# A change to a kernel

A Trainium2 kernel in Tile for eight cores. Each change is traced through the code before it is run; then its result is given, and at the end why.

## The inputs

From the reference program:

~~~python
kernel_name = 'mk_seq_preln_d1_jaxref_r4_345135'
~~~

The reference program's inputs, by name, type and shape, before any split over the cores:

~~~text
L0_attn_x: bfloat16 [1, 2048, 512]
L0_attn_ln1_g: bfloat16 [512]
L0_attn_ln1_b: bfloat16 [512]
L0_attn_ln2_g: bfloat16 [512]
L0_attn_ln2_b: bfloat16 [512]
L0_attn_tm_g: bfloat16 [512]
L0_attn_tm_b: bfloat16 [512]
L0_attn_time_decay: bfloat16 [512]
L0_attn_time_first: bfloat16 [512]
L0_attn_Wk: bfloat16 [512, 512]
L0_attn_Wv: bfloat16 [512, 512]
L0_attn_Wr: bfloat16 [512, 512]
L0_attn_Wo: bfloat16 [512, 512]
L0_attn_bo: bfloat16 [512]
L0_attn_cm_g: bfloat16 [512]
L0_attn_cm_b: bfloat16 [512]
L0_attn_Wck: bfloat16 [512, 2048]
L0_attn_Wcv: bfloat16 [2048, 512]
L0_attn_Wcr: bfloat16 [512, 512]
L0_ffn_gate_w: bfloat16 [512, 32]
L0_ffn_e_bias: bfloat16 [32]
L0_ffn_Wu: bfloat16 [32, 512, 256]
L0_ffn_Wd: bfloat16 [32, 256, 512]
L0_ffn_Wsu: bfloat16 [512, 1024]
L0_ffn_Wsd: bfloat16 [1024, 512]
~~~

## The kernel

This version passes the check below. Lines that stand in the diff are not repeated here, as marked.

~~~python
import concourse.bass as bass
import concourse.tile as tile
from concourse import mybir
BF = mybir.dt.bfloat16
F32 = mybir.dt.float32
I32 = mybir.dt.int32
U32 = mybir.dt.uint32
AF = mybir.ActivationFunctionType
OP = mybir.AluOpType
AX = mybir.AxisListType
GROUPS = [list(range(8))]
def input_shard_spec():
    return {"L0_attn_x": (None, ("core_a", "core_b", "hbm"), None)}
def kernel(tc, ins, outs):
    nc = tc.nc
# ... lines 16 to 22 stand in the diff
            def gate(ins_list, after):
                for d in ins_list:
                    tc.add_manual_dep(
                        d.ins,
                        after.ins.name,
                        mybir.DependencyInfo(mybir.DependencyClass.Sync, mybir.DependencyReason.DATA),
                        reason="keep the DMA queues short around an exchange",
                    )
# ... lines 31 to 37 stand in the diff
                return v, eng.dma_start(out=v[:], in_=ins[name][None, :].broadcast_to([128, n]))
            def wload(name, kk, n, pat="(p k) n -> p k n", pieces=1):
                w = W.tile([128, kk, n], BF, name="w_" + name)
                src = ins[name].rearrange(pat, k=kk)
                ds = []
                for i in range(pieces):
                    s = slice(i * kk // pieces, (i + 1) * kk // pieces)
                    ds.append(nc.sync.dma_start(out=w[:, s, :], in_=src[:, s, :]))
                return w, ds
            nc.sync.dma_start(out=x[:, 0, :], in_=xsrc[:, 0, :])
            for i in range(6):
                nc.scalar.dma_start(out=vb[:, i, :], in_=ins[vec_names[i]].rearrange("(p k) -> p k", k=4))
            nc.sync.dma_start(out=x[:, 1, :], in_=xsrc[:, 1, :])
            g1, _ = bvec("ln1_g", nc.sync)
            b1, _ = bvec("ln1_b", nc.sync)
# ... lines 53 to 58 stand in the diff
            g2, _ = bvec("ln2_g", nc.sync)
            b2, _ = bvec("ln2_b", nc.sync)
            wcr, _ = wload("Wcr", 4, 512)
            wck, d_ck = wload("Wck", 4, 2048, pieces=2)
            wcv, d_cv = wload("Wcv", 16, 512, pat="(k p) n -> p k n", pieces=2)
            gw, d_gw = wload("gate_w", 4, 32)
            ebias, d_eb = bvec("e_bias", nc.sync, 32)
            wsu, d_su = wload("Wsu", 4, 1024)
            wsd, d_sd = wload("Wsd", 8, 512, pat="(k p) n -> p k n")
# ... lines 68 to 75 stand in the diff
            hal2 = A.tile([128, 9, 4], F32, name="hal2")
            nc.vector.memset(hal1[:], 0.0)
            nc.vector.memset(hal2[:], 0.0)
            vev = A.tile([128, 8, 8], F32, name="vev")
            pid = nc.vector.partition_id()
            tl_i = W.tile([128, 256], I32, name="tl_i")
            nc.gpsimd.iota(tl_i[:], pattern=[[-1, 2], [-2, 128]], base=255, channel_multiplier=0)
            cf_i = W.tile([128, 8], I32, name="cf_i")
            nc.gpsimd.iota(cf_i[:], pattern=[[-256, 8]], base=7 * 256, channel_multiplier=0)
            ident = W.tile([128, 128], F32, name="ident")
            nc.gpsimd.memset(ident[:], 0.0)
            nc.gpsimd.affine_select(
                out=ident[:], in_=ident[:], compare_op=OP.not_equal, fill=1.0, base=0, pattern=[[-1, 128]], channel_multiplier=1
            )
            iot_i = W.tile([128, 32], I32, name="iot_i")
            nc.gpsimd.iota(iot_i[:], pattern=[[1, 32]], base=0, channel_multiplier=0)
            iot = W.tile([128, 32], F32, name="iot")
# ... lines 93 to 104 stand in the diff
                nc.vector.bn_stats(out=st[:], in_=src)
                nc.vector.bn_aggr(out=mv[:], in_=st[:])
                n = len(eps)
                ve = M.tile([128, n], F32, name="ve" + nm)
                rs = M.tile([128, n], F32, name="rs" + nm)
                for i, (sc, ep) in enumerate(eps):
                    nc.vector.tensor_scalar(
                        out=ve[:, i : i + 1], in0=mv[:, 1:2], scalar1=sc, scalar2=ep, op0=OP.mult, op1=OP.add
# ... lines 113 to 139 stand in the diff
                    (recv,) = cc.sems
                    inc = cc.remote_dma_broadcast_einops(dst, src, remote_sem=recv, repeat="R p f -> S p R f")
                    cc.wait_inc(recv, inc, acquire=[dst])
            def alternate(*gens):
                gens = list(gens)
                while gens:
                    for g in list(gens):
                        try:
                            next(g)
                        except StopIteration:
                            gens.remove(g)
            a = [A.tile([128, 512], F32, name=f"a{t}") for t in range(2)]
            xlnT = [A.tile([128, 4, 132], F32, name=f"xlnT{t}") for t in range(2)]
# ... lines 153 to 159 stand in the diff
            st0 = [None, None]
            def ln1(t):
                mv, rs = st0[t] = stats(x[:, t, :], [(1.0 + 1e-12, 1e-17), (1.0, 1e-5)], "0")
                yield
                t0 = M.tile([128, 512], F32, name="af")
                nc.vector.scalar_tensor_tensor(
# ... lines 166 to 173 stand in the diff
                        nc.scalar.activation(out=fac[:, :, h], in_=cf_i[:], func=AF.Exp, scale=td[:, h : h + 1])
                yield
                x1 = M.tile([128, 512], F32, name="big")
                nc.vector.scalar_tensor_tensor(out=x1[:], in0=t0[:], scalar=rs[:, 0:1], in1=b1[:], op0=OP.mult, op1=OP.add)
# ... lines 178 to 185 stand in the diff
                if t == 1:
# ... lines 187 to 193 stand in the diff
                n = 0
                for src in (hi, lo):
                    for k in range(4):
                        nc.tensor.matmul(ps[:], src[:, k, off : off + 128], w[:, k, :], start=n == 0, stop=n == 7)
                        n += 1
            mhi = [A.tile([128, 4, 128], BF, name=f"mhi{t}") for t in range(2)]
            mlo = [A.tile([128, 4, 128], BF, name=f"mlo{t}") for t in range(2)]
            r = [A.tile([128, 512], F32, name=f"r{t}") for t in range(2)]
            vpart = A.tile([128, 2, 4], F32, name="vpart")
            def mix(t):
                mixT = M.tile([128, 4, 128], F32, name="mixT")
                prev = xlnT[0][:, :, 1:129] if t == 1 else xlnT[1][:, :, 0:128]
                for k in range(4):
                    t0 = M.tile([128, 128], F32, name="mx", bufs=4)
                    nc.scalar.activation(out=t0[:], in_=xlnT[t][:, k, 1:129], func=AF.Copy, scale=tf[:, k : k + 1])
                    nc.vector.scalar_tensor_tensor(
                        out=mixT[:, k, :], in0=prev[:, k, :], scalar=omtf[:, k : k + 1], in1=t0[:], op0=OP.mult, op1=OP.add
                    )
                nc.scalar.activation(out=mhi[t][:], in_=mixT[:], func=AF.Copy)
                return mixT
# ... lines 214 to 220 stand in the diff
                        for k in range(4):
                            nc.tensor.matmul(ps[:, h, :], wv[:, k, h::4], src[:, k, :], start=n == 0, stop=n == 7)
                            n += 1
                return ps
            def vred(t, ps):
                for h in range(4):
                    junk = M.tile([128, 128], F32, name="junk")
                    nc.vector.scalar_tensor_tensor(
                        out=junk[:],
                        in0=ps[:, h, :],
                        scalar=1.0,
                        in1=decT[:, h, t * 128 : (t + 1) * 128],
                        op0=OP.mult,
                        op1=OP.mult,
# ... lines 235 to 251 stand in the diff
            rmm(0)
            for t in range(2):
                nc.gpsimd.tensor_scalar(
                    out=a[t][:], in0=x[:, t, :], scalar1=st0[t][0][:, 0:1], scalar2=st0[t][1][:, 1:2], op0=OP.subtract, op1=OP.mult
                )
            vsc = A.tile([128, 8, 2, 4], F32, name="vsc")
            vev4 = vev[:].rearrange("p c (t h) -> p c t h", t=2)
            g_vev = nc.vector.tensor_mul(out=vsc[:], in0=vev4, in1=fac[:, :, None, :].broadcast_to([128, 8, 2, 4]))
            gate(gate2, g_vev)
            vmix = A.tile([128, 4], F32, name="vmix")
            nc.vector.tensor_reduce(out=vmix[:], in_=vsc[:].rearrange("p c t h -> p h (c t)"), op=OP.add, axis=AX.X)
# ... lines 263 to 269 stand in the diff
                    nc.tensor.matmul(
                        vo[:], vB[:, j, h : h + 1].broadcast_to([128, 128]), wo[:, h, :], start=False, stop=j == 1 and h == 3
                    )
            xx2 = x2 = [A.tile([128, 512], F32, name=f"x2{t}") for t in range(2)]
            chi = [A.tile([128, 4, 132], BF, name=f"chi{t}") for t in range(2)]
            clo = [A.tile([128, 4, 132], BF, name=f"clo{t}") for t in range(2)]
            rc = [A.tile([128, 512], F32, name=f"r{t}") for t in range(2)]
            khi = [A.tile([128, 16, 128], BF, name=f"khi{t}") for t in range(2)]
# ... lines 278 to 284 stand in the diff
                nc.vector.tensor_mul(out=r[t][:], in0=r[t][:], in1=vo[:])
                nc.vector.tensor_add(out=x2[t][:], in0=r[t][:], in1=a[t][:])
                mv2, rs2 = stats(x2[t][:], [(1.0, 1e-12)], "2")
                t0 = M.tile([128, 512], F32, name="af")
# ... lines 289 to 302 stand in the diff
                if t == 1:
                    nc.vector.tensor_copy(out=last2[:], in_=xcT[:, :, 127])
                nc.vector.tensor_copy(out=chi[t][:, :, 2:130], in_=xcT[:])
                nc.vector.tensor_sub(out=clo[t][:, :, 2:130], in0=xcT[:], in1=chi[t][:, :, 2:130])
                if t == 0:
# ... lines 308 to 314 stand in the diff
                        for s in (chi[src], clo[src]):
                            for k in range(4):
                                nc.tensor.matmul(
                                    ps[:, j * 128 : (j + 1) * 128],
                                    wck[:, k, ii * 128 : (ii + 1) * 128],
                                    s[:, k, off : off + 128],
                                    start=n == 0,
                                    stop=n == 7,
                                )
                                n += 1
                    rl = M.tile([128, 512], F32, name="af")
                    nc.scalar.activation(out=rl[:], in_=ps[:], func=AF.Relu)
                    sq = M.tile([128, 512], F32, name="big")
                    nc.vector.tensor_mul(out=sq[:], in0=rl[:], in1=rl[:])
                    sl = slice(ig * 4, ig * 4 + 4)
                    sq4 = sq[:].rearrange("p (i t) -> p i t", i=4)
                    nc.scalar.activation(out=khi[src][:, sl, :], in_=sq4, func=AF.Copy)
                    nc.vector.tensor_sub(out=klo[src][:, sl, :], in0=sq4, in1=khi[src][:, sl, :])
                    yield
            def vcmm(src, nm, part, ps=None):
                if ps is None:
                    ps = PS.tile([128, 512], F32, name=nm)
                for ii in range(part * 8, part * 8 + 8):
# ... lines 338 to 388 stand in the diff
                nc.vector.tensor_add(out=sfc[:], in0=sc[:], in1=ebias[:])
                m8 = M.tile([128, 4, 8], F32, name="m8")
                gs = M.tile([128, 8], F32, name="gs")
                nc.vector.memset(gs[:], -3.0e38)
# ... lines 393 to 426 stand in the diff
                            nc.tensor.matmul(
                                ps[:, j * 128 : (j + 1) * 128],
                                wsu[:, k, ii * 128 : (ii + 1) * 128],
                                hhi[:, k, t, :],
                                start=k == 0,
                                stop=k == 3,
                            )
                    rl = M.tile([128, 512], BF, name="rle")
                    nc.scalar.activation(out=rl[:], in_=ps[:], func=AF.Relu)
                    nc.vector.tensor_mul(
                        out=sact[t][:, ig * 4 : ig * 4 + 4, :].rearrange("p i t -> p (i t)"), in0=rl[:], in1=rl[:]
                    )
            acc = [None, None]
            def shared_down(t):
                acc[t] = PS.tile([128, 512], F32, name=f"acc{t}")
                for ii in range(8):
                    nc.tensor.matmul(acc[t][:], sact[t][:, ii, :], wsd[:, ii, :], start=ii == 0, stop=False)
            for _ in kcmm(1, 1):
                pass
            vc1 = vcmm(0, "acc1", 0)
            vcmm(0, "acc1", 1, vc1)
            m1 = moe_in(1, vc1)
# ... lines 449 to 516 stand in the diff
            for t in range(2):
                nc.vector.tensor_add(out=om[:, t, :], in0=acc[t][:], in1=X1[t][:])
                broadcast(oall[:, t], om[:, t, :])
                nc.sync.dma_start(out=osrc[:, :, t, :], in_=oall[:, t])
~~~

## The check

Each version is built for the chip and then run in the instruction-level simulator with its race detector on. The run must end, and the outputs must be finite and agree with the reference within bounds. A version can fail by a data race, a semaphore race, a deadlock, NaN or inf, wrong values, a read of memory that it has not written, or a refusal by the build. The simulator fills memory that was never written with NaN and refuses most reads of bytes that still belong to an earlier tile. Tile gives a tile its slot at its first write; tiles of one tag take their slots in the order in which the code first writes them, while other ready work may be reordered; a deadlock over slots is found when the kernel is built.

## Change 1, to the kernel above

~~~diff
--- before.py
+++ after.py
@@ -16,7 +16,7 @@
     ins = {k.replace("L0_attn_", "").replace("L0_ffn_", ""): v for k, v in ins.items()}
     out = outs[0]
     with tc.sbuf_pool(name="wts", bufs=1) as W, tc.sbuf_pool(name="act", bufs=1) as A, tc.sbuf_pool(
-        name="exp", bufs=10
+        name="exp", bufs=9
     ) as E, tc.sbuf_pool(name="tmp", bufs=2) as M, tc.psum_pool(name="ps", bufs=1) as PS:
         ET = mybir.EngineType
         with tc.manual_schedule(engines={ET.PE, ET.DVE, ET.Activation, ET.Pool}):
@@ -31,7 +31,8 @@
             x = A.tile([128, 2, 512], BF, name="x")
             xsrc = ins["x"][0].rearrange("(p t) n -> p t n", t=2)
             vb = W.tile([128, 6, 4], BF, name="vb")
-            vec = W.tile([128, 6, 4], F32, name="vec")
+            vec = W.tile([128, 4, 4], F32, name="vec")
+            vecc = W.tile([128, 2, 4], F32, name="vecc")
             vec_names = ["time_decay", "tm_g", "tm_b", "time_first", "cm_g", "cm_b"]
             def bvec(name, eng, n=512):
                 v = W.tile([128, n], BF, name="b_" + name)
@@ -53,6 +54,10 @@
             wv, _ = wload("Wv", 4, 512)
             wr, _ = wload("Wr", 4, 512)
             wo, _ = wload("Wo", 4, 512)
+            mhalf = W.tile([128, 1], F32, name="mhalf")
+            nc.vector.memset(mhalf[:], -0.5)
+            tab = W.tile([128, 1], F32, name="tab")
+            nc.scalar.activation(out=tab[:], in_=mhalf[:], func=AF.Exp)
             bo = W.tile([128, 512], BF, name="bo")
             nc.vector.memset(bo[:], 0.0)
             nc.sync.dma_start(out=bo[0:1, :], in_=ins["bo"][None, :])
@@ -68,8 +73,6 @@
             gate2 = d_ck[1:] + d_cv + d_gw + [d_eb] + d_su + d_sd
             warm = W.tile([128, 512], BF, name="warm")
             nc.vector.memset(warm[:], 0.0)
-            mhalf = W.tile([128, 1], F32, name="mhalf")
-            nc.vector.memset(mhalf[:], -0.5)
             ones = W.tile([128, 128], BF, name="ones")
             nc.vector.memset(ones[:], 1.0)
             hal1 = A.tile([128, 9, 4], F32, name="hal1")
@@ -93,12 +96,26 @@
             nc.gpsimd.tensor_copy(out=iot[:], in_=iot_i[:])
             identb = W.tile([128, 128], BF, name="identb")
             nc.gpsimd.tensor_copy(out=identb[:], in_=ident[:])
-            cbT = A.tile([128, 2, 128], BF, name="cbT")
-            nc.gpsimd.memset(cbT[:], 0.0)
+            phalf = W.tile([128, 1], F32, name="phalf")
+            nc.vector.memset(phalf[:], 0.5)
+            def late_consts():
+                nc.gpsimd.tensor_copy(out=vecc[:], in_=vb[:, 4:6, :])
+                tri = W.tile([128, 128], BF, name="tri")
+                nc.gpsimd.memset(tri[:], 1.0)
+                nc.gpsimd.affine_select(
+                    out=tri[:], in_=tri[:], compare_op=OP.is_ge, fill=0.0, base=0, pattern=[[1, 128]], channel_multiplier=-1
+                )
+                io_i = W.tile([128, 256], I32, name="io_i")
+                nc.gpsimd.iota(io_i[:], pattern=[[1, 256]], base=1, channel_multiplier=0)
+                slots = W.tile([128, 256], BF, name="slots")
+                nc.gpsimd.tensor_copy(out=slots[:], in_=io_i[:])
+                return tri, slots
             wps = PS.tile([128, 512], F32, name="acc0")
-            def keep_warm(n):
-                for _ in range(n):
-                    nc.tensor.matmul(wps[:], warm[:, 0:128], warm[:], start=True, stop=True)
+            def keep_warm(n, dst=None):
+                for i in range(n):
+                    nc.tensor.matmul(wps[:] if dst is None else dst[i], warm[:, 0:128], warm[:], start=True, stop=True)
+            init_y = PS.tile([128, 4, 256], F32, name="yT")
+            init_c = PS.tile([128, 512], F32, name="cbb")
             def stats(src, eps, nm):
                 st = M.tile([128, 6], F32, name="st" + nm)
                 mv = M.tile([128, 2], F32, name="mv" + nm)
@@ -113,27 +130,27 @@
                     )
                 nc.gpsimd.tensor_tensor(out=rs[:], in0=ve[:], in1=mhalf[:].broadcast_to([128, n]), op=OP.pow)
                 return mv, rs
-            def normalize(dst, src, mv, rs, nm, on_act):
-                if on_act:
-                    r_ = M.tile([128, 1], F32, name="nm" + nm)
-                    nc.vector.tensor_scalar(out=r_[:], in0=mv[:, 0:1], scalar1=rs, scalar2=-1.0, op0=OP.mult, op1=OP.mult)
-                    nc.scalar.activation(out=dst, in_=src, func=AF.Identity, scale=rs, bias=r_[:])
+            def normalize(dst, src, mv, rs):
+                nc.vector.tensor_scalar(out=dst, in0=src, scalar1=mv[:, 0:1], scalar2=rs, op0=OP.subtract, op1=OP.mult)
+            def transpose(src, wide):
+                if wide:
+                    ps = PS.tile([128, 4, 256], F32, name="yT")
+                    tp = [ps[:, k, 0:128] for k in range(4)]
                 else:
-                    nc.vector.tensor_scalar(out=dst, in0=src, scalar1=mv[:, 0:1], scalar2=rs, op0=OP.subtract, op1=OP.mult)
-            def transpose(src):
-                ps = PS.tile([128, 4, 128], F32, name="mm", bufs=5)
+                    ps = [PS.tile([128, 2, 128], F32, name="mm", bufs=3) for _ in range(2)]
+                    tp = [ps[k // 2][:, k % 2, :] for k in range(4)]
                 for k in range(4):
-                    nc.tensor.transpose(ps[:, k, :], src[:, k::4], ident[:])
-                return ps
+                    nc.tensor.transpose(tp[k], src[:, k::4], ident[:])
+                return ps, tp
             def affine_cols(dst, src, g, b):
                 for k in range(4):
-                    if k % 2 == 0:
+                    if k < 2:
                         nc.scalar.activation(
-                            out=dst[:, k, :], in_=src[:, k, :], func=AF.Identity, scale=g[:, k : k + 1], bias=b[:, k : k + 1]
+                            out=dst[:, k, :], in_=src[k], func=AF.Identity, scale=g[:, k : k + 1], bias=b[:, k : k + 1]
                         )
                     else:
                         nc.vector.tensor_scalar(
-                            out=dst[:, k, :], in0=src[:, k, :], scalar1=g[:, k : k + 1], scalar2=b[:, k : k + 1], op0=OP.mult, op1=OP.add
+                            out=dst[:, k, :], in0=src[k], scalar1=g[:, k : k + 1], scalar2=b[:, k : k + 1], op0=OP.mult, op1=OP.add
                         )
             def broadcast(dst, src):
                 with tc.collective(replica_groups=GROUPS, shared_outs=[dst], sems=1) as cc:
@@ -153,7 +170,8 @@
             xhi = [A.tile([128, 4, 128], BF, name=f"xhi{t}") for t in range(2)]
             xlo = [A.tile([128, 4, 128], BF, name=f"xlo{t}") for t in range(2)]
             last1 = A.tile([128, 4], F32, name="last1")
-            td, tmg, tmb, tf, cmg, cmb = [vec[:, i, :] for i in range(6)]
+            td, tmg, tmb, tf = [vec[:, i, :] for i in range(4)]
+            cmg, cmb = vecc[:, 0, :], vecc[:, 1, :]
             decT = W.tile([128, 4, 256], F32, name="decT")
             fac = W.tile([128, 8, 4], F32, name="fac")
             omtf = W.tile([128, 4], F32, name="omtf")
@@ -166,8 +184,9 @@
                     out=t0[:], in0=x[:, t, :], scalar=mv[:, 0:1], in1=g1[:], op0=OP.subtract, op1=OP.mult
                 )
                 if t == 1:
-                    nc.vector.tensor_copy(out=vec[:], in_=vb[:])
-                    nc.vector.tensor_scalar(out=omtf[:], in0=tf, scalar1=-1.0, scalar2=1.0, op0=OP.mult, op1=OP.add)
+                    nc.gpsimd.tensor_copy(out=vec[:, 0, :], in_=vb[:, 0, :])
+                    nc.gpsimd.tensor_copy(out=vec[:, 1:4, :], in_=vb[:, 1:4, :])
+                    nc.gpsimd.tensor_scalar(out=omtf[:], in0=tf, scalar1=-1.0, scalar2=1.0, op0=OP.mult, op1=OP.add)
                     for h in range(4):
                         nc.scalar.activation(out=decT[:, h, :], in_=tl_i[:], func=AF.Exp, scale=td[:, h : h + 1])
                     for h in range(4):
@@ -178,8 +197,8 @@
                 mv1, rs1 = stats(x1[:], [(1.0, 1e-12)], "1")
                 yield
                 xn = M.tile([128, 512], F32, name="xn")
-                normalize(xn[:], x1[:], mv1, rs1[:], "1", t == 0)
-                tp = transpose(xn)
+                normalize(xn[:], x1[:], mv1, rs1[:])
+                _, tp = transpose(xn, t == 1)
                 keep_warm(2)
                 yield
                 affine_cols(xlnT[t][:, :, 1:129], tp, tmg, tmb)
@@ -187,7 +206,9 @@
                     nc.vector.tensor_copy(out=last1[:], in_=xlnT[1][:, :, 128])
                 nc.vector.tensor_copy(out=xhi[t][:], in_=xlnT[t][:, :, 1:129])
                 nc.vector.tensor_sub(out=xlo[t][:], in0=xlnT[t][:, :, 1:129], in1=xhi[t][:])
-            keep_warm(26)
+            keep_warm(2, [init_y[:, 0:2, :].rearrange("p a b -> p (a b)"), init_y[:, 2:4, :].rearrange("p a b -> p (a b)")])
+            keep_warm(1, [init_c[:]])
+            keep_warm(25)
             alternate(ln1(0), ln1(1))
             broadcast(hal1[:, 1:9, :], last1[:])
             def mm_tok(ps, hi, lo, w, off=0):
@@ -214,7 +235,7 @@
             def mixlo(t, mixT):
                 nc.vector.tensor_sub(out=mlo[t][:], in0=mixT[:], in1=mhi[t][:])
             def vmm(t):
-                ps = PS.tile([128, 4, 128], F32, name="mm", bufs=5)
+                ps = PS.tile([128, 4, 128], F32, name="mm", bufs=3)
                 for h in range(4):
                     n = 0
                     for src in (xhi[t], xlo[t]):
@@ -235,17 +256,18 @@
                         accum_out=vpart[:, t, h : h + 1],
                     )
             def rmm(t):
-                ps = PS.tile([128, 512], F32, name="mm", bufs=5)
+                ps = PS.tile([128, 512], F32, name="mm", bufs=3)
                 mm_tok(ps, mhi[t], mlo[t], wr)
                 nc.scalar.activation(out=r[t][:], in_=ps[:], func=AF.Sigmoid)
             vps0 = vmm(0)
+            vps1 = vmm(1)
+            vred(0, vps0)
             m1 = mix(1)
-            vps1 = vmm(1)
-            mixlo(1, m1)
-            vred(0, vps0)
-            rmm(1)
             vred(1, vps1)
             broadcast(vev[:], vpart[:].rearrange("p t h -> p (t h)"))
+            tri, slots = late_consts()
+            mixlo(1, m1)
+            rmm(1)
             nc.vector.tensor_copy(out=xlnT[1][:, :, 0], in_=hal1[:, bass.ds(pid, 1), :].rearrange("p o k -> p (o k)"))
             m0 = mix(0)
             mixlo(0, m0)
@@ -263,7 +285,7 @@
             vB = A.tile([128, 2, 4], BF, name="vB")
             nc.vector.tensor_copy(out=vB[:, 0], in_=vmix[:])
             nc.vector.tensor_sub(out=vB[:, 1], in0=vmix[:], in1=vB[:, 0])
-            vo = PS.tile([128, 512], F32, name="mm", bufs=5)
+            vo = PS.tile([128, 512], F32, name="mm", bufs=3)
             nc.tensor.matmul(vo[:], ones[:], bo[:], start=True, stop=False)
             for j in range(2):
                 for h in range(4):
@@ -278,7 +300,7 @@
             klo = [A.tile([128, 16, 128], BF, name=f"klo{t}") for t in range(2)]
             last2 = A.tile([128, 4], F32, name="last2")
             def rcmm(t):
-                ps = PS.tile([128, 512], F32, name="mm", bufs=5)
+                ps = PS.tile([128, 512], F32, name="mm", bufs=3)
                 mm_tok(ps, chi[t], clo[t], wcr, off=2)
                 nc.scalar.activation(out=rc[t][:], in_=ps[:], func=AF.Sigmoid)
             def ln2(t):
@@ -289,14 +311,15 @@
                 nc.vector.scalar_tensor_tensor(
                     out=t0[:], in0=x2[t][:], scalar=mv2[:, 0:1], in1=g2[:], op0=OP.subtract, op1=OP.mult
                 )
-                yield
+                if t == 1:
+                    yield
                 c1 = M.tile([128, 512], F32, name="big")
                 nc.vector.scalar_tensor_tensor(out=c1[:], in0=t0[:], scalar=rs2[:], in1=b2[:], op0=OP.mult, op1=OP.add)
                 mv3, rs3 = stats(c1[:], [(1.0, 1e-12)], "3")
                 yield
                 cn = M.tile([128, 512], F32, name="xn")
-                normalize(cn[:], c1[:], mv3, rs3[:], "3", t == 0)
-                tp = transpose(cn)
+                normalize(cn[:], c1[:], mv3, rs3[:])
+                _, tp = transpose(cn, t == 1)
                 yield
                 xcT = M.tile([128, 4, 128], F32, name="mixT")
                 affine_cols(xcT, tp, cmg, cmb)
@@ -308,7 +331,7 @@
                     rcmm(0)
             def kcmm(src, off):
                 for ig in range(4):
-                    ps = PS.tile([128, 512], F32, name="mm", bufs=5)
+                    ps = PS.tile([128, 512], F32, name="mm", bufs=3)
                     for j in range(4):
                         ii = ig * 4 + j
                         n = 0
@@ -338,51 +361,73 @@
                     for s, kk in enumerate((khi[src], klo[src])):
                         nc.tensor.matmul(ps[:], kk[:, ii, :], wcv[:, ii, :], start=ii == 0 and s == 0, stop=ii == 15 and s == 1)
                 return ps
-            keep_warm(18)
-            alternate(ln2(0), ln2(1))
+            keep_warm(26)
+            l0, l1 = ln2(0), ln2(1)
+            next(l0)
+            next(l1)
+            next(l0)
+            next(l1)
+            next(l0, None)
+            next(l1)
+            next(l1, None)
             for t in range(2):
                 nc.gpsimd.tensor_add(out=xx2[t][:], in0=x2[t][:], in1=x[:, t, :])
             broadcast(hal2[:, 1:9, :], last2[:])
             hsel = A.tile([128, 4], F32, name="hsel")
             g_hal2 = nc.gpsimd.tensor_copy(out=hal2[:, 0, :], in_=hal2[:, 0, :])
-            for _ in kcmm(0, 2):
-                pass
-            rcmm(1)
+            k0 = kcmm(0, 2)
+            next(k0)
+            next(k0)
+            next(k0)
             nc.vector.tensor_copy(out=hsel[:], in_=hal2[:, bass.ds(pid, 1), :].rearrange("p o k -> p (o k)"))
             nc.vector.tensor_copy(out=chi[1][:, :, 1], in_=hsel[:])
             nc.vector.tensor_sub(out=clo[1][:, :, 1], in0=hsel[:], in1=chi[1][:, :, 1])
+            next(k0)
+            rcmm(1)
             X1 = [A.tile([128, 512], F32, name=f"a{t}") for t in range(2)]
             hhi = A.tile([128, 4, 2, 128], BF, name="hhi")
             hlo = A.tile([128, 4, 2, 128], BF, name="hlo")
-            def topk_mask(dst, src, kk, n, nm):
+            hb_y = W.tile([128, 4, 512], BF, name="decT")
+            hb = hb_y[:, 0:2, :]
+            ysb = hb_y[:, 2:4, :].rearrange("p a (b c) -> p (a b) c", b=2)
+            S = A.tile([128, 2, 4, 256], BF, name="khi0")
+            ST = A.tile([128, 4, 4, 128], BF, name="klo0")
+            hgT = [A.tile([128, 4, 256], BF, name=f"hgT{i}") for i in range(2)]
+            scb = A.tile([128, 2, 32], BF, name="scb")
+            memb = A.tile([128, 2, 4], BF, name="memb")
+            cnt_i = A.tile([128, 4], I32, name="cnt_i")
+            def topk_eq(src, kk, n, nm):
                 mx = M.tile([128, 8], F32, name="mx8" + nm)
                 ix = M.tile([128, 8], U32, name="ix8" + nm)
-                ixf = M.tile([128, 8], F32, name="ixf" + nm)
+                eq = M.tile([128, kk, n], F32, name="eq" + nm)
                 nc.vector.max(out=mx[:], in_=src)
                 nc.vector.max_index(out=ix[:], in_max=mx[:], in_values=src)
-                nc.vector.tensor_copy(out=ixf[:], in_=ix[:])
-                nc.vector.tensor_scalar(out=dst, in0=iot[:, :n], scalar1=ixf[:, 0:1], scalar2=None, op0=OP.is_equal)
-                for j in range(1, kk):
-                    nc.vector.scalar_tensor_tensor(
-                        out=dst, in0=iot[:, :n], scalar=ixf[:, j : j + 1], in1=dst, op0=OP.is_equal, op1=OP.add
-                    )
+                nc.vector.tensor_tensor(
+                    out=eq[:],
+                    in0=iot_i[:, None, :n].broadcast_to([128, kk, n]),
+                    in1=ix[:, :kk, None].broadcast_to([128, kk, n]),
+                    op=OP.is_equal,
+                )
+                return eq
             def moe_in(t, vc):
                 nc.vector.tensor_mul(out=rc[t][:], in0=rc[t][:], in1=vc[:])
                 nc.vector.tensor_add(out=X1[t][:], in0=rc[t][:], in1=xx2[t][:])
                 mv4, rs4 = stats(X1[t][:], [(1.0, 1e-5)], "4")
                 hn = M.tile([128, 512], F32, name="xn")
-                normalize(hn[:], X1[t][:], mv4, rs4[:], "4", True)
-                yield
-                tp = transpose(hn)
-                nc.scalar.activation(out=hhi[:, :, t, :], in_=tp[:], func=AF.Copy)
-                nc.vector.tensor_sub(out=hlo[:, :, t, :], in0=tp[:], in1=hhi[:, :, t, :])
-                lg = PS.tile([128, 512], F32, name="mm", bufs=5)
+                normalize(hn[:], X1[t][:], mv4, rs4[:])
+                yield
+                ps, tp = transpose(hn, True)
+                tpa = ps[:, :, 0:128]
+                nc.scalar.activation(out=hhi[:, :, t, :], in_=tpa, func=AF.Copy)
+                nc.vector.tensor_sub(out=hlo[:, :, t, :], in0=tpa, in1=hhi[:, :, t, :])
+                nc.scalar.activation(out=hb[:, t, :], in_=hn[:], func=AF.Copy)
+                yield
+                lg = PS.tile([128, 512], F32, name="cbb")
                 n = 0
                 for src in (hhi, hlo):
                     for k in range(4):
                         nc.tensor.matmul(lg[:, 0:32], src[:, k, t, :], gw[:, k, :], start=n == 0, stop=n == 7)
                         n += 1
-                yield
                 sc = M.tile([128, 32], F32, name="sc")
                 nc.scalar.activation(out=sc[:], in_=lg[:, 0:32], func=AF.Sigmoid)
                 sfc = M.tile([128, 32], F32, name="sfc")
@@ -393,34 +438,53 @@
                 for g in range(4):
                     nc.vector.max(out=m8[:, g, :], in_=sfc[:, g * 8 : (g + 1) * 8])
                 nc.vector.tensor_add(out=gs[:, 0:4], in0=m8[:, :, 0], in1=m8[:, :, 1])
+                eqg = topk_eq(gs[:], 2, 4, "g")
                 gm = M.tile([128, 4], F32, name="gm")
-                topk_mask(gm[:], gs[:], 2, 4, "g")
+                nc.vector.tensor_add(out=gm[:], in0=eqg[:, 0, :], in1=eqg[:, 1, :])
                 ms = M.tile([128, 32], F32, name="ms")
                 nc.vector.tensor_mul(
                     out=ms[:].rearrange("p (g e) -> p g e", g=4),
                     in0=sfc[:].rearrange("p (g e) -> p g e", g=4),
                     in1=gm[:, :, None].broadcast_to([128, 4, 8]),
                 )
+                eqe = topk_eq(ms[:], 4, 32, "e")
                 sel = M.tile([128, 32], F32, name="sel")
-                topk_mask(sel[:], ms[:], 4, 32, "e")
+                nc.vector.tensor_reduce(out=sel[:], in_=eqe[:].rearrange("p j e -> p e j"), op=OP.add, axis=AX.X)
+                nc.vector.tensor_reduce(
+                    out=memb[:, t, :], in_=sel[:].rearrange("p (g e) -> p g e", g=4), op=OP.max, axis=AX.X
+                )
+                yield
+                rk = PS.tile([128, 512], F32, name="cbb")
+                nc.tensor.matmul(rk[:, 0:4], tri[:], memb[:, t, :], start=True, stop=t == 1)
+                if t == 0:
+                    nc.tensor.matmul(rk[:, 0:4], ones[:], memb[:, 1, :], start=False, stop=True)
+                    for u in (1, 0):
+                        nc.tensor.matmul(rk[:, 4:8], ones[:], memb[:, u, :], start=u == 1, stop=u == 0)
                 wsel = M.tile([128, 32], F32, name="wsel")
                 wsum = M.tile([128, 1], F32, name="wsum")
                 nc.vector.scalar_tensor_tensor(
                     out=wsel[:], in0=sel[:], scalar=1.0, in1=sc[:], op0=OP.mult, op1=OP.mult, accum_out=wsum[:]
                 )
+                pos = M.tile([128, 4], F32, name="pos")
+                nc.vector.tensor_mul(out=pos[:], in0=rk[:, 0:4], in1=memb[:, t, :])
+                if t == 0:
+                    nc.vector.tensor_scalar(out=cnt_i[:], in0=rk[:, 4:8], scalar1=1.0, scalar2=None, op0=OP.max)
                 nc.vector.tensor_scalar(out=wsum[:], in0=wsum[:], scalar1=1e-20, scalar2=None, op0=OP.add)
-                winv = M.tile([128, 1], F32, name="winv")
-                nc.vector.reciprocal(out=winv[:], in_=wsum[:])
-                cb = M.tile([128, 32], F32, name="cb")
-                nc.vector.tensor_scalar(out=cb[:], in0=wsel[:], scalar1=winv[:], scalar2=2.5, op0=OP.mult, op1=OP.mult)
-                yield
-                cbp = PS.tile([128, 512], F32, name="mm", bufs=5)
-                nc.tensor.transpose(cbp[0:32, 0:128], cb[:], ident[:])
-                nc.vector.tensor_copy(out=cbT[0:32, t, :], in_=cbp[0:32, 0:128])
+                for g in range(4):
+                    if g == 1:
+                        winv = M.tile([128, 1], F32, name="winv")
+                        nc.vector.reciprocal(out=winv[:], in_=wsum[:])
+                    if g == 2:
+                        cb = M.tile([128, 32], F32, name="cb")
+                        nc.vector.tensor_scalar(out=cb[:], in0=wsel[:], scalar1=winv[:], scalar2=2.5, op0=OP.mult, op1=OP.mult)
+                        nc.gpsimd.tensor_tensor(out=scb[:, t, :], in0=cb[:], in1=phalf[:].broadcast_to([128, 32]), op=OP.pow)
+                    nc.vector.tensor_scalar(
+                        out=S[:, t, g, :], in0=slots[:], scalar1=pos[:, g : g + 1], scalar2=None, op0=OP.is_equal
+                    )
             sact = [A.tile([128, 8, 128], BF, name=f"sact{t}") for t in range(2)]
             def shared_up(t):
                 for ig in range(2):
-                    ps = PS.tile([128, 512], F32, name="mm", bufs=5)
+                    ps = PS.tile([128, 512], F32, name="mm", bufs=3)
                     for j in range(4):
                         ii = ig * 4 + j
                         for k in range(4):
@@ -449,68 +513,151 @@
             next(m1)
             vc0 = vcmm(1, "acc0", 0)
             next(m1)
+            next(m1)
             vcmm(1, "acc0", 1, vc0)
-            next(m1)
+            next(m1, None)
+            shared_up(1)
             m0 = moe_in(0, vc0)
             next(m0)
-            shared_up(1)
             shared_down(1)
             next(m0)
-            next(m1, None)
+            next(m0)
             shared_up(0)
             shared_down(0)
-            next(m0)
             next(m0, None)
             def eload(e):
                 wu = E.tile([128, 4, 256], BF, name="wu")
                 wd = E.tile([128, 2, 512], BF, name="wd")
                 d1 = nc.sync.dma_start(out=wu[:], in_=ins["Wu"][e].rearrange("(p k) i -> p k i", k=4))
                 d2 = nc.sync.dma_start(out=wd[:], in_=ins["Wd"][e].rearrange("(k p) n -> p k n", p=128))
-                if e < 10:
+                if e < 9:
                     gate([d1, d2], g_hal2)
                 return wu, wd
-            def eup(e, wu):
-                ps = PS.tile([128, 512], F32, name="mm", bufs=5)
+            banks = [PS.tile([128, 512], F32, name="mm", bufs=3) for _ in range(3)]
+            yT = PS.tile([128, 4, 256], F32, name="yT")
+            cbb_full = PS.tile([128, 512], F32, name="cbb")
+            cbb = cbb_full[:, 0:256]
+            keep_warm(5, [b_[:] for b_ in banks] + [yT[:, i : i + 2, :].rearrange("p a b -> p (a b)") for i in (0, 2)])
+            turns = [0]
+            def bank():
+                turns[0] += 1
+                return banks[turns[0] % 3]
+            def gather(g):
+                for half in range(2):
+                    ps = bank()[:].rearrange("p (a b) -> p a b", a=2)
+                    for kk in range(2):
+                        for t in (1, 0):
+                            nc.tensor.matmul(
+                                ps[:, kk, :], hb[:, t, half * 2 + kk :: 4], S[:, t, g, :], start=t == 1, stop=t == 0
+                            )
+                    dst = hgT[g % 2][:, half * 2 : half * 2 + 2, :]
+                    if half == 0:
+                        nc.scalar.activation(out=dst, in_=ps, func=AF.Copy)
+                    else:
+                        nc.vector.tensor_copy(out=dst, in_=ps)
+            def turn(g):
+                ps = bank()[:].rearrange("p (a b) -> p a b", a=4)
+                for st in range(2):
+                    for t in range(2):
+                        nc.tensor.matmul(
+                            ps[:, st * 2 + t, :], S[:, t, g, st * 128 : (st + 1) * 128], identb[:], start=True, stop=True
+                        )
+                nc.scalar.activation(out=ST[:, g, :, :], in_=ps, func=AF.Copy)
+            def shaped(ap, g):
+                return ap.shape_from_register(nc.tensor.shape_register(g))
+            def eup(g, e, wu):
+                ps = bank()[:].rearrange("p (a b) -> p a b", a=2)
+                for t in (1, 0):
+                    nc.tensor.matmul(
+                        shaped(cbb, g),
+                        scb[:, t, e : e + 1].broadcast_to([128, 128]),
+                        shaped(S[:, t, g, :], g),
+                        start=t == 1,
+                        stop=t == 0,
+                    )
                 for j in range(2):
                     for k in range(4):
                         nc.tensor.matmul(
-                            ps[:, j * 256 : (j + 1) * 256],
+                            shaped(ps[:, j, :], g),
                             wu[:, k, j * 128 : (j + 1) * 128],
-                            hhi[:, k].rearrange("p t c -> p (t c)"),
+                            shaped(hgT[g % 2][:, k, :], g),
                             start=k == 0,
                             stop=k == 3,
                         )
-                cbb = PS.tile([128, 256], F32, name="cbb", bufs=1)
-                nc.tensor.matmul(cbb[:], identb[:, e : e + 1].broadcast_to([128, 128]), cbT[:].rearrange("p t c -> p (t c)"), start=True, stop=True)
-                rl = M.tile([128, 512], BF, name="rle")
-                nc.scalar.activation(out=rl[:], in_=ps[:], func=AF.Relu)
-                t1 = M.tile([128, 512], BF, name="t1e")
-                nc.vector.tensor_mul(out=t1[:], in0=rl[:], in1=rl[:])
-                ae = M.tile([128, 512], BF, name="ae", bufs=3)
-                nc.vector.tensor_mul(
-                    out=ae[:].rearrange("p (j t) -> p j t", j=2),
-                    in0=t1[:].rearrange("p (j t) -> p j t", j=2),
-                    in1=cbb[:, None, :].broadcast_to([128, 2, 256]),
-                )
+                rl = M.tile([128, 2, 256], BF, name="rle")
+                nc.scalar.activation(out=rl[:], in_=ps, func=AF.Relu)
+                ae = M.tile([128, 2, 256], BF, name="ae", bufs=4)
+                cb2 = cbb[:, None, :].broadcast_to([128, 2, 256])
+                if e % 2 == 0:
+                    w = M.tile([128, 2, 256], F32, name="af")
+                    nc.vector.tensor_mul(out=w[:], in0=rl[:], in1=cb2)
+                    nc.scalar.activation(out=ae[:], in_=w[:], func=AF.Square)
+                else:
+                    w = M.tile([128, 2, 256], BF, name="t1e")
+                    nc.vector.tensor_mul(out=w[:], in0=rl[:], in1=cb2)
+                    nc.vector.tensor_mul(out=ae[:], in0=w[:], in1=w[:])
                 return ae
-            def edown(e, wd, ae):
-                for t in range(2):
+            def edown(g, e, wd, ae):
+                for ob in range(4):
                     for j in range(2):
                         nc.tensor.matmul(
-                            acc[t][:],
-                            ae[:, j * 256 + t * 128 : j * 256 + (t + 1) * 128],
-                            wd[:, j, :],
-                            start=False,
-                            stop=e == 31 and j == 1,
+                            shaped(yT[:, ob, :], g),
+                            wd[:, j, ob * 128 : (ob + 1) * 128],
+                            shaped(ae[:, j, :], g),
+                            start=e % 8 == 0 and j == 0 and ob % 2 == 0,
+                            stop=e % 8 == 7 and j == 1 and ob % 2 == 1,
                         )
+            yb = [None, None]
+            def leave(g):
+                nc.scalar.activation(out=ysb[:, 0:2, :], in_=yT[:, 0:2, :], func=AF.Copy)
+                nc.vector.tensor_copy(out=ysb[:, 2:4, :], in_=yT[:, 2:4, :])
+            def turn_y(g):
+                for st in range(2):
+                    ps = bank()
+                    for ob in range(4):
+                        nc.tensor.matmul(
+                            ps[:, ob * 128 : (ob + 1) * 128],
+                            ysb[:, ob, st * 128 : (st + 1) * 128],
+                            identb[:],
+                            start=True,
+                            stop=True,
+                        )
+                    yb[st] = M.tile([128, 512], BF, name="yb")
+                    if st == 0:
+                        nc.vector.tensor_copy(out=yb[st][:], in_=ps[:])
+                    else:
+                        nc.scalar.activation(out=yb[st][:], in_=ps, func=AF.Copy)
+            def combine(g):
+                for st in range(2):
+                    for t in range(2):
+                        nc.tensor.matmul(
+                            acc[t][:], ST[:, g, st * 2 + t, :], yb[st][:], start=False, stop=g == 3 and st == 1
+                        )
+            gather(0)
+            keep_warm(1, [cbb_full[:]])
+            for g in range(4):
+                n_g = nc.tensor.value_load(cnt_i[0:1, g : g + 1], min_val=1, max_val=256)
+                nc.tensor.move_shape([nc.tensor.shape_register(g)], [[(1, n_g)]])
             pend = []
-            for e in range(32):
-                wu, wd = eload(e)
-                pend.append((e, wd, eup(e, wu)))
-                if len(pend) > 2:
-                    edown(*pend.pop(0))
-            for p_ in pend:
-                edown(*p_)
+            later = {}
+            for i in range(32 + 5):
+                g, e = i // 8, i
+                if i < 32:
+                    wu, wd = eload(e)
+                    pend.append((g, e, wd, eup(g, e, wu)))
+                if e % 8 == 3 and g < 4:
+                    turn(g)
+                if e % 8 == 5 and g < 3:
+                    gather(g + 1)
+                for f in later.pop(i, []):
+                    f()
+                if pend and (len(pend) > 2 or i >= 32):
+                    q = pend.pop(0)
+                    edown(*q)
+                    if q[1] % 8 == 7:
+                        leave(q[0])
+                        later[i + 1] = [lambda g_=q[0]: turn_y(g_)]
+                        later[i + 2] = [lambda g_=q[0]: combine(g_)]
             om = A.tile([128, 2, 512], BF, name="x")
             osrc = out[0].rearrange("(r p t) n -> p r t n", r=8, t=2)
             oall = W.tile([128, 2, 8, 512], BF, name="w_Wck")
~~~

### Trace

1. Hunks in order.
 - Pool `exp` goes from 10 to 9 bufs.
 - `vec` splits into `vec` and `vecc`.
 - `mhalf` moves up, and `tab` gets an early Exp.
 - `cbT` goes. `phalf` and `late_consts` (tri, io_i, slots) arrive.
 - `keep_warm` takes destinations. `init_y` and `init_c` arrive.
 - `normalize`, `transpose` and `affine_cols` are rewritten. Tag `mm` drops from 5 to 3; `yT` is new.
 - `vec` and `omtf` move to Pool.
 - The vmm/mix/rmm order changes, and `ln2` and `k0` are stepped by hand.
 - `hb_y`, `S` and `ST` reuse tags `decT`, `khi0` and `klo0`. `hgT`, `scb`, `memb` and `cnt_i` arrive.
 - The router uses `topk_eq`, with ranks by matmul.
 - The expert loop now gathers tokens per group, with matmul sizes from shape registers.

2. PSUM. `mm` 3, `acc0` 1, `acc1` 1, `yT` 128x4x256 F32 = 4096 B = 2, `cbb` 1. That is 8 banks of 2 KiB, exactly the 8 that the Trainium skill's PSUM page gives. Each matmul output stays in one bank: `yT[:, ob, :]` is 1 KiB, and `init_y[:, 0:2, :]` is 2 KiB from a bank start.

3. SBUF bytes per partition, each tile rounded up to 32 B.
 - E: 9 x (2048 + 2048) = 36864.
 - W: weights 12288 + 4096 + 16384 + 16384 + 256 + 8192 + 8192, vectors 4096 + 64, `decT` 4096, `bo` and `warm` 2048, `tl_i` 1024, `io_i` 1024, `slots` 512, `tri`, `ones` and `identb` 768, `ident` 512, and 704 of small tiles: 80640.
 - A: 60864, with `hgT` 4096 and khi/klo 16384.
 - M: `af`, `big`, `xn`, `mixT` 16384; `mx` 2048; `junk` 1024; `rle` and `t1e` 4096; `ae` 4096; `yb` 2048; `eqe` 1024; the rest 3712: 34432.
 - Sum 212800. Of 224 KiB less 16 KiB, about 208 KiB is usable. It fits, though tightly; with 10 expert slots it would not.

4. Do the reused tags overlap live data? `S` takes `khi0` (4096 B in both uses). Its first write is the last stage of `moe_in(1)`, after `vcmm(0, "acc1", 1, vc1)`, the last reader of `khi[0]`. `ST` is written in `turn`, later still. `hb` takes `decT`, last read by `vred(1, vps1)`. All three close by code order, which Tile turns into waits.

5. Generator counts. `ln2(0)` has two yields and is called three times. `ln2(1)` has three and is called four times. `moe_in` has three yields; m1 and m0 each get four calls. `kcmm(0, 2)` does its fourth piece before its fourth yield, so four calls finish it. No work is dropped.

6. Slots of `mm`, bufs 3: ln1(0) takes 0 and 1, vps0 2, vps1 0, rmm(1) 1, rmm(0) 2, vo 0, ln2(0) 1 and 2, rcmm(0) 0. `vo` was last read by the multiplies in l0's and l1's first steps, before rcmm(0). Each earlier tile's reader stands before the reuse, so no cycle forms. `cbb` with one slot: `lg` is read by Sigmoid before `rk` is written, and m1's `rk` is read by `pos` before m0's `lg`.

7. Late constants. `vecc` is copied before ln2 uses `cmg`. `tri` and `slots` are bound before moe_in runs. `td` comes from Pool's copy of `vec`, which stands before the Exp activations.

8. Ranks. `tri[p, c]` is 1 for c >= p, so its matmul gives an inclusive rank. For t=0 all of t=1's members are added, and `memb[:, 1, :]` is ready because m1 finished first. `start=u == 1` on columns 4:8 clears the bank's bits, yet columns 0:4 are already complete; bits are cleared, not data. Non-members have pos 0 and slots run 1..256, exact in BF16. `cnt_i` is the total, at least 1.

9. Are columns past the count read unwritten? `eup` writes only n_g columns, while Relu and the multiply read 256. `keep_warm(5, ...)` zeroes the three banks and both `yT` banks, and `keep_warm(1, [cbb_full[:]])` covers `cbb`. Stale columns are therefore finite. `S` is all zero in slots above the count, so `ST` rows there are zero and stale `yb` adds nothing.

10. `yT` accumulation. At e%8=0, ob=0, j=0 start clears the bank's bits. ob=0, j=1 adds. ob=1, j=0 has no start, finds clear bits and overwrites. ob=2 starts the second bank. By the Trainium skill's PSUM rule this is a sound form for two groups open at once in a bank. Middle expert e=4 only adds. e=7 ends the group, and `leave` follows before group 1's first down matmul.

11. The loop. i=2 pops e0; i=9 pops e7, leaves group 0, then turn_y at 10 and combine at 11. At i=33 e31 pops, then 34 and 35 run, inside range(37). `turn` at 3, 11, 19, 27 precedes each combine. `gather(g+1)` at e%8=5 writes the other `hgT`, last read by group g-1. `yb` has two slots, read by combine before the next turn_y.

12. Scaling. `scb` is sqrt(2.5 w), and ae = (relu x sqrt c)^2 = c relu^2, with weights non-negative; unselected experts give zero. Features: `hb[:, t, k::4]` matches the `(p k)` layout of `Wu`, and `yT` blocks of 128 match `Wd`'s columns. `accum` into `acc[t]` keeps start=False after shared_down.

13. Operand legality. Pool touches only SBUF. `topk_eq` compares I32 with U32, small values exact in the Vector engine's fp32. `memb` is a max into BF16, not a sum. One oddity: `nc.scalar.activation(out=yb[st][:], in_=ps, func=AF.Copy)` in `turn_y` passes a tile without `[:]`, while the line above it uses `ps[:]`. Whether the builder takes a bare tile is not shown by the code; it is no hardware fault.

14. Weighing. No race, cycle or wrong index was found. The riskiest new access is the full 256-column read after a shortened matmul, closed by `keep_warm(5, ...)` and `keep_warm(1, [cbb_full[:]])`. What remains is a build refusal, from the tight SBUF margin or the bare `ps`. The forecast is a pass.

Verdict before the run: it passes the check (chance of passing: 69 in 100).

### Result

The version passed the check.

## Why change 1 passed

A near version read memory that it had not written, or went out of bounds:

~~~text
concourse.bass_interp.WorkerFailure: Worker process crashed during simulation: 1 (exit code 1), 2 (exit code 1), 3 (exit code 1), 4 (exit code 1), 5 (exit code 1), 6 (exit code 1), 7 (exit code 1), 8 (exit code 1)
Worker 1 raised RuntimeError: Attempt to read data for psum tensor mm_1348 (id: 41) accessed memory that's potentially conflicting with
- mm_1234 (line 487, id: 36)
(The other workers' errors are in this exception's `raised`, and on stderr.)
~~~

From that version to this one (the hunks that bear on the fault; 3 others are left out):

~~~diff
--- before.py
+++ after.py
@@ -534,7 +534,16 @@
                     gate([d1, d2], g_hal2)
                 return wu, wd
+            banks = [PS.tile([128, 512], F32, name="mm", bufs=3) for _ in range(3)]
+            yT = PS.tile([128, 4, 256], F32, name="yT")
+            cbb_full = PS.tile([128, 512], F32, name="cbb")
+            cbb = cbb_full[:, 0:256]
+            keep_warm(5, [b_[:] for b_ in banks] + [yT[:, i : i + 2, :].rearrange("p a b -> p (a b)") for i in (0, 2)])
+            turns = [0]
+            def bank():
+                turns[0] += 1
+                return banks[turns[0] % 3]
             def gather(g):
                 for half in range(2):
-                    ps = PS.tile([128, 2, 256], F32, name="mm", bufs=3)
+                    ps = bank()[:].rearrange("p (a b) -> p a b", a=2)
                     for kk in range(2):
                         for t in (1, 0):
@@ -544,9 +553,9 @@
                     dst = hgT[g % 2][:, half * 2 : half * 2 + 2, :]
                     if half == 0:
-                        nc.scalar.activation(out=dst, in_=ps[:], func=AF.Copy)
+                        nc.scalar.activation(out=dst, in_=ps, func=AF.Copy)
                     else:
-                        nc.vector.tensor_copy(out=dst, in_=ps[:])
+                        nc.vector.tensor_copy(out=dst, in_=ps)
             def turn(g):
-                ps = PS.tile([128, 4, 128], F32, name="mm", bufs=3)
+                ps = bank()[:].rearrange("p (a b) -> p a b", a=4)
                 for st in range(2):
                     for t in range(2):
@@ -590,24 +598,21 @@
                     nc.vector.tensor_mul(out=ae[:], in0=w[:], in1=w[:])
                 return ae
-            yT = [None] * 4
             def edown(g, e, wd, ae):
-                if e % 8 == 0:
-                    yT[g] = PS.tile([128, 4, 256], F32, name="yT")
                 for ob in range(4):
                     for j in range(2):
                         nc.tensor.matmul(
-                            shaped(yT[g][:, ob, :], g),
+                            shaped(yT[:, ob, :], g),
                             wd[:, j, ob * 128 : (ob + 1) * 128],
                             shaped(ae[:, j, :], g),
                             start=e % 8 == 0 and j == 0 and ob % 2 == 0,
-                            stop=e % 8 == 7 and j == 1,
+                            stop=e % 8 == 7 and j == 1 and ob % 2 == 1,
                         )
             yb = [None, None]
             def leave(g):
-                nc.scalar.activation(out=ysb[:, 0:2, :], in_=yT[g][:, 0:2, :], func=AF.Copy)
-                nc.vector.tensor_copy(out=ysb[:, 2:4, :], in_=yT[g][:, 2:4, :])
+                nc.scalar.activation(out=ysb[:, 0:2, :], in_=yT[:, 0:2, :], func=AF.Copy)
+                nc.vector.tensor_copy(out=ysb[:, 2:4, :], in_=yT[:, 2:4, :])
             def turn_y(g):
                 for st in range(2):
-                    ps = PS.tile([128, 512], F32, name="mm", bufs=3)
+                    ps = bank()
                     for ob in range(4):
                         nc.tensor.matmul(
@@ -630,4 +635,5 @@
                         )
             gather(0)
+            keep_warm(1, [cbb_full[:]])
             for g in range(4):
                 n_g = nc.tensor.value_load(cnt_i[0:1, g : g + 1], min_val=1, max_val=256)
~~~

The place most likely to break is a full-width read of a PSUM buffer whose matmuls are cut to a run-time count. `eup` writes through `shaped(ps[:, j, :], g)`, yet Relu reads all of `ps`, and the multiply reads 256 columns of `cbb`.

Columns past the count need an earlier write belonging to the same tile. Here `banks`, `yT` and `cbb_full` are each allocated once. `keep_warm(5, ...)` and `keep_warm(1, [cbb_full[:]])` fill them at full width, and `bank()` afterwards rotates over those same three tiles. The columns left over then hold finite values of the same tile. `S` is zero in slots above the count, so the matching `ST` rows drop them.

The near version took a new `mm` tile at each use. Its message says a read of `mm_1348` met memory "potentially conflicting with" `mm_1234`: the unwritten columns still belonged to the slot's earlier tile. The message does not name the instruction, but `gather`, `turn` and `turn_y` write every column that they read, which leaves Relu in `eup` as the reader; the changed lines of `eup` are among the hunks left out. The deciding rule, that most reads of bytes still owned by an earlier tile are refused, comes from the check and the message. The near version's fresh `yT` tiles had the same exposure, and its `cbb`, whose old line is not printed, probably too; neither is run.

On a chip. No chip run of this version is shown, and a pass in the simulator leaves that open.

The trace in hindsight. The forecast was right. Step 9 decided it, naming both `keep_warm` calls and the zero slots of `S`; it spoke of finite data, while the near version failed on ownership of bytes.

Step 6 holds: the multiply by `vo` is the first statement of `ln2`, so both reads fall in the first steps, before rcmm(0). Its slot list skips the transpose of `moe_in`, rightly, since that uses `yT`.

Step 3's total rests partly on tiles summed as "the rest 3712", which the page does not itemise.

The result settles step 13's doubt: the build takes `in_=ps` for a bare tile. It also settles that the SBUF pools fit.

To carry over. When matmul widths come from a shape register but readers take the full width, check that each tile read was itself written at full width once; data left by an earlier tile in the slot does not count.
